# A change to a kernel

A Trainium2 kernel in Tile for eight cores. Each change is traced through the code before it is run; then its result is given, and at the end why.

## The inputs

From the reference program:

~~~python
kernel_name = 'mk_metaformer_d2_conv_nchw128_f904db'
~~~

The reference program's inputs, by name, type and shape, before any split over the cores:

~~~text
x: bfloat16 [32, 128, 32, 32]
L0_conv_gamma: bfloat16 [128]
L0_conv_beta: bfloat16 [128]
L0_conv_w_in: bfloat16 [256, 128]
L0_conv_b_in: bfloat16 [256]
L0_conv_w_ih: bfloat16 [512, 256]
L0_conv_b_ih: bfloat16 [512]
L0_conv_w_hh: bfloat16 [512, 512]
L0_conv_b_hh: bfloat16 [512]
L0_conv_w_out: bfloat16 [128, 512]
L0_conv_b_out: bfloat16 [128]
L0_ffn_router_w: bfloat16 [128, 8]
L0_ffn_router_b: bfloat16 [8]
L0_ffn_expert_w: bfloat16 [8, 128, 128]
L0_ffn_expert_b: bfloat16 [8, 128]
L1_conv_kernel: bfloat16 [128, 9, 1, 128]
L1_conv_bias: bfloat16 [128]
L1_ffn_W: bfloat16 [128, 128]
L1_ffn_V: bfloat16 [128, 128]
L1_ffn_gamma: bfloat16 [128]
L1_ffn_beta: bfloat16 [128]
~~~

## The kernel

This version passes the check below.

~~~python
from contextlib import ExitStack
import concourse.bass as bass
from concourse import mybir
from concourse.libnrt import PhysicalAddress, get_dma_mask_from_physical, logical_to_physical_core_id
from concourse.masks import make_identity
F32, F16, BF = mybir.dt.float32, mybir.dt.float16, mybir.dt.bfloat16
I32 = mybir.dt.int32
AF = mybir.ActivationFunctionType
ALU = mybir.AluOpType
AX = mybir.AxisListType
PSUM = bass.MemoryType.PSUM
GROUPS = [list(range(8))]
WARM = 28
WARM1 = 6
WARM_PE = 36
LATE = range(4, 8)
L, NC_ = 64, 64
TOL = 2.0 ** -7
SM = dict(gamma=0, beta=1, b_in=2, b_ih=4, b_hh=8, b_out=12, cb=13, g1=14, b1=15)
def input_shard_spec():
    return {"x": (("core_a", "core_b", "hbm"), None, None, None)}
def kernel(tc, ins, outs):
    nc = tc.nc
    mm, act, dve, pool = nc.tensor.matmul, nc.scalar.activation, nc.vector, nc.gpsimd
    out = outs[0]
    with tc.tile_pool(name="keep", bufs=1) as kp, tc.tile_pool(name="wk", bufs=2) as wk, \
            tc.tile_pool(name="pr", bufs=2, space=PSUM) as pr, tc.tile_pool(name="pw", bufs=4, space=PSUM) as pw:
        rnn_scope = ExitStack()
        rn = rnn_scope.enter_context(tc.tile_pool(name="rnn", bufs=1))
        dr = rnn_scope.enter_context(tc.tile_pool(name="dr", bufs=3, space=bass.MemoryType.DRAM))
        pre_scope = ExitStack()
        pre = pre_scope.enter_context(tc.tile_pool(name="pre", bufs=1))
        wide = [False, 0]
        def ps(long=False):
            if wide[0]:
                if long:
                    return pr.tile([128, 512], F32, name="accA")
                wide[1] += 1
                if wide[1] % 3 == 0:
                    return pr.tile([128, 512], F32, name="accB")
            return pw.tile([128, 512], F32, name="w")
        x_sb = kp.tile([128, 4096], BF, name="x_sb")
        for i in range(4):
            (nc.sync, nc.scalar)[i % 2].dma_start(out=x_sb[:, i * 1024:(i + 1) * 1024], in_=ins["x"][i].rearrange("c h w -> c (h w)"))
        idf = kp.tile([128, 128], F32, name="idf")
        make_identity(nc, idf[:])
        win_r = pre.tile([128, 2, 128], BF, name="win_r")
        nc.sync.dma_start(out=win_r[:], in_=ins["L0_conv_w_in"].rearrange("(m p) k -> p m k", p=128))
        wih_r = pre.tile([128, 4, 256], BF, name="wih_r")
        nc.scalar.dma_start(out=wih_r[:], in_=ins["L0_conv_w_ih"].rearrange("(m p) k -> p m k", p=128))
        wbig = pre.tile([128, 4, 512], BF, name="wbig")
        nc.sync.dma_start(out=wbig[:], in_=ins["L0_conv_w_hh"].rearrange("(m p) k -> p m k", p=128))
        smb = kp.tile([128, 16], BF, name="smb")
        for n_, (key, name, n) in enumerate((
                ("gamma", "L0_conv_gamma", 1), ("beta", "L0_conv_beta", 1), ("b_in", "L0_conv_b_in", 2),
                ("b_ih", "L0_conv_b_ih", 4), ("b_hh", "L0_conv_b_hh", 4), ("b_out", "L0_conv_b_out", 1),
                ("cb", "L1_conv_bias", 1), ("g1", "L1_ffn_gamma", 1), ("b1", "L1_ffn_beta", 1))):
            nc.sync.dma_start(out=smb[:, SM[key]:SM[key] + n], in_=ins[name].rearrange("(j p) -> p j", p=128))
        wout_r = kp.tile([128, 512], BF, name="wout_r")
        nc.sync.dma_start(out=wout_r[:], in_=ins["L0_conv_w_out"][:, :])
        rw = kp.tile([128, 8], BF, name="rw")
        nc.sync.dma_start(out=rw[:], in_=ins["L0_ffn_router_w"][:, :])
        rb1 = kp.tile([1, 8], BF, name="rb1")
        nc.sync.dma_start(out=rb1[:], in_=ins["L0_ffn_router_b"].rearrange("(o e) -> o e", o=1))
        ew = kp.tile([128, 8, 128], BF, name="ew")
        nc.sync.dma_start(out=ew[:], in_=ins["L0_ffn_expert_w"].rearrange("e d c -> d e c"))
        eb = kp.tile([128, 128], BF, name="eb")
        pool.memset(eb[:], 0.0)
        nc.sync.dma_start(out=eb[8:16, :], in_=ins["L0_ffn_expert_b"][:, :])
        ck = kp.tile([128, 9, 128], BF, name="ck")
        nc.sync.dma_start(out=ck[:], in_=ins["L1_conv_kernel"].rearrange("c k o d -> c (k o) d"))
        w1r = kp.tile([128, 128], BF, name="w1r")
        nc.sync.dma_start(out=w1r[:], in_=ins["L1_ffn_W"][:, :])
        v1r = kp.tile([128, 128], BF, name="v1r")
        nc.sync.dma_start(out=v1r[:], in_=ins["L1_ffn_V"][:, :])
        tch = kp.tile([128, 1], F32, name="tch")
        dve.memset(tch[:], 1.0)
        act(tch[:], tch[:], AF.Sqrt)
        one = kp.tile([128, 128], BF, name="one")
        dve.memset(one[:], 1.0)
        onef = kp.tile([128, 1], F32, name="onef")
        dve.memset(onef[:], 1.0)
        avg = kp.tile([128, 1], BF, name="avg")
        dve.memset(avg[:], 1.0 / 128)
        eps6 = kp.tile([128, 1], F32, name="eps6")
        dve.memset(eps6[:], 1e-6)
        nh = kp.tile([128, 32], F32, name="nh")
        dve.memset(nh[:], -0.5)
        idb = kp.tile([128, 128], BF, name="idb")
        idh = kp.tile([128, 128], F16, name="idh")
        cen = kp.tile([128, 128], BF, name="cen")
        dve.tensor_scalar(out=cen[:], in0=idf[:], scalar1=1.0 / 128, scalar2=None, op0=ALU.subtract)
        cenf = kp.tile([128, 128], F32, name="cenf")
        dve.tensor_scalar(out=cenf[:], in0=idf[:], scalar1=1.0 / 128, scalar2=None, op0=ALU.subtract)
        dve.tensor_copy(idb[:], idf[:])
        dve.tensor_copy(idh[:], idf[:])
        rbp = kp.tile([128, 4, 8], F32, name="rbp")
        for e in range(8):
            pool.memset(rbp[:, :, e:e + 1], -1e-6 * e)
        xg = rn.tile([128, 64, 4, 66], F16, name="xg")
        pool.memset(xg[:, :, :, 0:2], 0.0)
        gt = [kp.tile([128, 512], F16, name=f"gt{i}") for i in range(4)]
        for i in range(4):
            pool.memset(gt[i][:], 0.0)
        def center(xs, n, stat_rhs=None):
            pc = ps()
            mm(pc[:, 0:n], lhsT=cen[:], rhs=xs, start=True, stop=True)
            xc = wk.tile([128, 512], F16, name="xc", bufs=4)
            act(xc[:, 0:n], pc[:, 0:n], AF.Copy)
            yield 1
            sq = wk.tile([128, 512], BF, name="sq")
            act(sq[:, 0:n], pc[:, 0:n], AF.Square)
            yield 1
            pl = ps()
            plv = pl[:, 0:64].rearrange("p (j e) -> p j e", j=4)
            for j in range(n // 128):
                if stat_rhs is not None:
                    mm(plv[:, j, 0:8], lhsT=xc[:, j * 128:(j + 1) * 128], rhs=stat_rhs, start=True, stop=True)
                mm(plv[:, j, 8:9], lhsT=sq[:, j * 128:(j + 1) * 128], rhs=avg[:], start=True, stop=True)
            return xc, plv
        def rstd(plv, n, eps, dt):
            v = wk.tile([128, 4], F32, name="v4", bufs=4)
            j = n // 128
            act(v[:, 0:j], plv[:, 0:j, 8], AF.Copy, bias=eps)
            r = wk.tile([128, 4], dt, name="r4" + ("h" if dt == F16 else "f"), bufs=4)
            pool.tensor_tensor(out=r[:, 0:j], in0=v[:, 0:j], in1=nh[:, 0:j], op=ALU.pow)
            return r
        def spread(r, n=512, pr_=None):
            if pr_ is None:
                pr_ = ps()
            for j in range(n // 128):
                mm(pr_[:, j * 128:(j + 1) * 128], lhsT=r[:, j:j + 1].broadcast_to([128, 128]), rhs=idh[:], start=True, stop=True)
            return pr_
        ln0 = rn.tile([128, 64, 64], F16, name="ln0")
        sq0 = pre.tile([128, 8, 512], BF, name="sq0")
        r0 = kp.tile([128, 32], F16, name="r0")
        s0 = kp.tile([128, 32], F32, name="s0")
        bsum = kp.tile([128, 2, 8], F32, name="bsum")
        whh = kp.tile([128, 4, 512], BF, name="whh")
        wih = kp.tile([128, 2, 512], BF, name="wih")
        wou = kp.tile([128, 4, 128], BF, name="wou")
        win = kp.tile([128, 256], F32, name="win")
        wv1 = kp.tile([128, 2, 128], BF, name="wv1")
        w1T, v1T = wv1[:, 0, :], wv1[:, 1, :]
        pl0 = [pr.tile([128, 16], F32, name="accA"), pr.tile([128, 16], F32, name="accB")]
        dm = pr.tile([128, 128], F32, name="accB")
        def warm(k):
            for _ in range(k):
                mm(dm[:], lhsT=one[:], rhs=one[:], start=True, stop=True)
        def win_transpose():
            p = ps()
            for m in range(2):
                mm(p[:, m * 128:(m + 1) * 128], lhsT=win_r[:, m, :], rhs=idb[:], start=True, stop=True)
            dve.tensor_copy(win[:], p[:, 0:256])
        def transpose(w, k):
            p = ps()
            for m in range(4):
                mm(p[:, m * 128:(m + 1) * 128], lhsT=w[:, m, k * 128:(k + 1) * 128], rhs=idb[:], start=True, stop=True)
            return p
        def sqrts(h):
            sl = slice(16 * h, 16 * h + 16)
            act(s0[:, sl], pl0[h][:], AF.Sqrt, bias=eps6[:])
            with nc.allow_low_precision("fp16 is enough for a scale"):
                dve.reciprocal(out=r0[:, sl], in_=s0[:, sl])
        def variance(j):
            pc = ps()
            mm(pc[:], lhsT=cen[:], rhs=x_sb[:, j * 512:(j + 1) * 512], start=True, stop=True)
            act(sq0[:, j], pc[:], AF.Square)
        def varsum(j):
            for i in range(4):
                c = 4 * (j % 4) + i
                mm(pl0[j // 4][:, c:c + 1], lhsT=sq0[:, j, i * 128:(i + 1) * 128], rhs=avg[:], start=True, stop=True)
        def scale(j):
            pr_ = spread(r0[:, 4 * j:4 * j + 4])
            dve.scalar_tensor_tensor(out=ln0[:, :, 8 * j:8 * (j + 1)].rearrange("c p k -> c k p"),
                                     in0=pr_[:].rearrange("c (k p) -> c k p", p=64), scalar=1.0,
                                     in1=x_sb[:, j * 512:(j + 1) * 512].rearrange("c (k p) -> c k p", p=64),
                                     op0=ALU.mult, op1=ALU.mult, accum_out=bsum[:, 0, j:j + 1])
        def square(j):
            pc = ps()
            mm(pc[:], lhsT=cen[:], rhs=ln0[:, :, 8 * j:8 * j + 8], start=True, stop=True)
            jq = wk.tile([128, 512], BF, name="jk")
            act(jq[:], pc[:], AF.Square, accum_out=bsum[:, 1, j:j + 1])
        ENG = {mybir.EngineType.PE, mybir.EngineType.Activation, mybir.EngineType.DVE}
        order = ExitStack()
        order.enter_context(tc.manual_schedule(engines=ENG))
        warm(24)
        variance(0)
        variance(1)
        for j in range(2, 8):
            varsum(j - 2)
            variance(j)
            if j == 5:
                win_transpose()
                sqrts(0)
            warm(4)
        scale(0)
        scale(1)
        varsum(6)
        varsum(7)
        sqrts(1)
        for j in range(2, 8):
            scale(j)
            square(j - 2)
        square(6)
        square(7)
        psm = ps()
        mm(psm[:, 0:8], lhsT=cenf[:], rhs=bsum[:, 0, :], start=True, stop=True)
        part0 = kp.tile([128, 2], F32, name="part0")
        dve.tensor_reduce(out=part0[:, 0:1], in_=psm[:, 0:8], axis=AX.X, op=ALU.add)
        dve.tensor_reduce(out=part0[:, 1:2], in_=bsum[:, 1, :], axis=AX.X, op=ALU.add)
        sm = kp.tile([128, 16], F32, name="sm")
        dve.tensor_copy(sm[:], smb[:])
        bg = kp.tile([128, 4], F32, name="bg")
        dve.tensor_tensor(out=bg[:], in0=sm[:, 4:8], in1=sm[:, 8:12], op=ALU.add)
        for k in range(2):
            act(wih[:, k, :], transpose(wih_r, k)[:], AF.Copy)
        for k in range(2):
            act(whh[:, k, :], transpose(wbig, k)[:], AF.Copy)
        pw2 = transpose(wbig, 2)
        warm(24)
        act(tch[:], tch[:], AF.Tanh)
        def allreduce(part, tag, k=2):
            every = kp.tile([128, 8, k], F32, name="every" + tag)
            tot = kp.tile([128, k], F32, name="tot" + tag)
            with tc.collective(replica_groups=GROUPS, shared_outs=[every[:]], sems=1) as cc:
                (recv,) = cc.sems
                inc = cc.remote_dma_broadcast_einops(every[:], part[:], remote_sem=recv, repeat="R p f -> S p R f")
                cc.wait_inc(recv, inc, acquire=[every[:]])
            dve.tensor_reduce(out=tot[:], in_=every[:].rearrange("p r f -> p f r"), axis=AX.X, op=ALU.add)
            return tot
        def bn_affine(s1, s2, g, b, tag, now=None):
            mv = kp.tile([128, 6], F32, name="mv" + tag)
            n = 1.0 / 32768
            dve.scalar_tensor_tensor(out=mv[:, 2:3], in0=s1, scalar=n * n, in1=s1, op0=ALU.mult, op1=ALU.mult)
            dve.scalar_tensor_tensor(out=mv[:, 2:3], in0=s2, scalar=n, in1=mv[:, 2:3], op0=ALU.mult, op1=ALU.subtract)
            dve.tensor_scalar(out=mv[:, 2:3], in0=mv[:, 2:3], scalar1=0.0, scalar2=1e-5, op0=ALU.max, op1=ALU.add)
            pool.tensor_tensor(out=mv[:, 1:2], in0=mv[:, 2:3], in1=nh[:, 0:1], op=ALU.pow)
            if now:
                now(mv[:, 1:2])
            dve.tensor_scalar(out=mv[:, 4:5], in0=s1, scalar1=-n, scalar2=None, op0=ALU.mult)
            dve.tensor_tensor(out=mv[:, 3:4], in0=mv[:, 1:2], in1=g, op=ALU.mult)
            dve.scalar_tensor_tensor(out=mv[:, 5:6], in0=mv[:, 4:5], scalar=mv[:, 3:4], in1=b, op0=ALU.mult, op1=ALU.add)
            return mv[:, 3:4], mv[:, 5:6]
        wg = kp.tile([128, 256], F32, name="wg")
        dve.tensor_scalar(out=wg[:], in0=win[:], scalar1=sm[:, 0:1], scalar2=None, op0=ALU.mult)
        tot0 = allreduce(part0, "0")
        wa = kp.tile([128, 256], F16, name="wa")
        wz = kp.tile([128, 256], F16, name="wz")
        def weights0(r):
            dve.tensor_copy(whh[:, 2, :], pw2[:])
            dve.tensor_scalar(out=wa[:], in0=wg[:], scalar1=r, scalar2=None, op0=ALU.mult)
            pz0 = ps()
            mm(pz0[:, 0:256], lhsT=cen[:], rhs=wa[:], start=True, stop=True)
            act(wz[:, 0:128], pz0[:, 0:128], AF.Copy)
            act(wz[:, 128:256], pz0[:, 128:256], AF.Copy)
        a0, c0 = bn_affine(tot0[:, 0:1], tot0[:, 1:2], sm[:, 0:1], sm[:, 1:2], "0", weights0)
        pb = ps()
        for m in range(2):
            mm(pb[:, m:m + 1], lhsT=win[:, m * 128:(m + 1) * 128], rhs=c0, start=True, stop=True)
        bz = kp.tile([128, 2], F32, name="bz")
        dve.tensor_tensor(out=bz[:], in0=pb[:, 0:2], in1=sm[:, 2:4], op=ALU.add)
        dve.tensor_copy(whh[:, 3, :], transpose(wbig, 3)[:])
        def misc():
            p = ps()
            for k in range(4):
                mm(p[:, k * 128:(k + 1) * 128], lhsT=wout_r[:, k * 128:(k + 1) * 128], rhs=idb[:], start=True, stop=True)
            dve.tensor_copy(wou[:].rearrange("p a b -> p (a b)"), p[:])
            yield 1
            p = ps()
            mm(p[:, 256:384], lhsT=w1r[:], rhs=idb[:], start=True, stop=True)
            mm(p[:, 384:512], lhsT=v1r[:], rhs=idb[:], start=True, stop=True)
            dve.tensor_copy(wv1[:].rearrange("p a b -> p (a b)"), p[:, 256:512])
            yield 1
            prb = ps()
            mm(prb[:, 0:8], lhsT=one[0:1, :], rhs=rb1[:], start=True, stop=True)
            dve.tensor_tensor(out=rbp[:], in0=rbp[:], in1=prb[:, None, 0:8].broadcast_to([128, 4, 8]), op=ALU.add)
            yield 1
            pvv = ps()
            mm(pvv[:, 0:128], lhsT=v1r[:], rhs=v1r[:], start=True, stop=True)
            vab = wk.tile([128, 128], F32, name="vab")
            vrs = kp.tile([128, 1], F32, name="vrs")
            act(vab[:], pvv[:, 0:128], AF.Abs, accum_out=vrs[:])
            dve.tensor_scalar(out=bad[:, 0:1], in0=vrs[:], scalar1=1.21, scalar2=None, op0=ALU.is_gt)
        flg = kp.tile([1, 1], I32, name="flg")
        bad = kp.tile([128, 2], F32, name="bad")
        order.close()
        pre_scope.close()
        rn2 = rnn_scope.enter_context(tc.tile_pool(name="rnn2", bufs=1, reuse_waits="tile"))
        HA = rn2.tile([128, L, 2, NC_], F16, name="HA")
        HB = rn2.tile([128, L, 2, NC_], F16, name="HB")
        t2 = kp.tile([128, L, NC_], F16, name="t2")
        ln = kp.tile([128, L, NC_], F16, name="ln")
        order = ExitStack()
        order.enter_context(tc.manual_schedule(engines=ENG))
        hwA = [kp.tile([128, 2, NC_], F16, name=f"hwA{i}") for i in range(2)]
        hwB = [kp.tile([128, 2, NC_], F16, name=f"hwB{i}") for i in range(2)]
        def gates(p0, np_):
            n = 64 * np_
            inp = wk.tile([128, 2, 512], F16, name="inp")
            for m in range(2):
                pz = ps()
                mm(pz[:, 0:n], lhsT=wz[:, m * 128:(m + 1) * 128], rhs=ln0[:, p0:p0 + np_, :], start=True, stop=True)
                th = wk.tile([128, 512], F32, name="th")
                act(th[:, 0:n], pz[:, 0:n], AF.Tanh, bias=bz[:, m:m + 1])
                dve.scalar_tensor_tensor(out=inp[:, m, 0:n], in0=pz[:, 0:n], scalar=bz[:, m:m + 1], in1=th[:, 0:n],
                                         op0=ALU.add, op1=ALU.subtract)
                yield m + 1
            for m in range(4):
                pg = ps()
                for k in range(2):
                    mm(pg[:, 0:n], lhsT=wih[:, k, m * 128:(m + 1) * 128], rhs=inp[:, k, 0:n], start=k == 0, stop=k == 1)
                dst = xg[:, p0:p0 + np_, m, 2:66]
                src = pg[:, 0:n].rearrange("c (p k) -> c p k", p=np_)
                if m % 2 == 0:
                    act(dst, src, AF.Identity, bias=bg[:, m:m + 1])
                else:
                    dve.tensor_scalar(out=dst, in0=src, scalar1=bg[:, m:m + 1], scalar2=None, op0=ALU.add)
                if m % 2:
                    yield 1
        def step(p, shift, hin, hout):
            o = 1 if shift else 2
            g = xg[:, p, :, o:o + NC_]
            if hin is None:
                act(hout[0], g[:, 0:2, :], AF.Tanh)
                act(hout[1], g[:, 2:4, :], AF.Tanh)
                return
            acc = [pr.tile([128, 2, NC_], F32, name="accA"), pr.tile([128, 2, NC_], F32, name="accB")]
            for s in range(2):
                mm(acc[s][:], lhsT=idh[:], rhs=g[:, 2 * s:2 * s + 2, :], start=True, stop=False, skip_group_check=True)
            def w(k, m, last=False):
                mm(acc[m // 2][:, m % 2, :], lhsT=whh[:, k, m * 128:(m + 1) * 128], rhs=hin[k // 2][:, k % 2, :],
                   start=False, stop=last, skip_group_check=True)
            for k in range(2):
                for m in range(4):
                    w(k, m)
            for s in range(2):
                for k in (2, 3):
                    for m in (2 * s, 2 * s + 1):
                        w(k, m, k == 3)
                act(hout[s], acc[s][:], AF.Tanh)
        def post(p0, np_, by_dma, ig):
            P = slice(p0, p0 + np_)
            n, nj = 64 * np_, np_ // 2
            po = ps()
            for k in range(4):
                h = (HA if k < 2 else HB)[:, P, k % 2, :]
                mm(po[:, 0:n], lhsT=wou[:, k, :], rhs=h, start=k == 0, stop=k == 3)
                if k == 1:
                    yield 1
            t = wk.tile([128, 512], F16, name="t", bufs=4)
            dve.scalar_tensor_tensor(out=t[:, 0:n].rearrange("c (p k) -> c p k", p=np_), in0=po[:, 0:n].rearrange("c (p k) -> c p k", p=np_),
                                     scalar=sm[:, 12:13], in1=x_sb[:].rearrange("c (k p) -> c p k", p=L)[:, P, :],
                                     op0=ALU.add, op1=ALU.add)
            yield 2
            xc, plv = yield from center(t[:, 0:n], n, rw[:])
            rs = rstd(plv, n, 1e-5, F32)
            yield 2
            J = slice(0, nj)
            lg = wk.tile([128, 4, 8], F32, name="lg")
            dve.tensor_tensor(out=lg[:, J], in0=plv[:, J, 0:8], in1=rs[:, J, None].broadcast_to([128, nj, 8]), op=ALU.mult)
            dve.tensor_tensor(out=lg[:, J], in0=lg[:, J], in1=rbp[:, J], op=ALU.add)
            m8 = wk.tile([128, 4, 8], F32, name="m8")
            for j in range(nj):
                dve.max(m8[:, j, :], lg[:, j, :])
            s2 = wk.tile([128, 4, 1], F32, name="s2")
            dve.tensor_tensor(out=s2[:, J], in0=m8[:, J, 0:1], in1=m8[:, J, 1:2], op=ALU.add)
            u = wk.tile([128, 4, 8], F32, name="u")
            dve.scalar_tensor_tensor(out=u[:, J], in0=lg[:, J], scalar=2.0, in1=s2[:, J].broadcast_to([128, nj, 8]), op0=ALU.mult, op1=ALU.subtract)
            mk = wk.tile([128, 4, 8], F32, name="mk")
            dve.tensor_tensor(out=mk[:, J], in0=lg[:, J], in1=m8[:, J, 1:2].broadcast_to([128, nj, 8]), op=ALU.is_ge)
            mr = wk.tile([128, 4, 8], F32, name="mr")
            dve.tensor_tensor(out=mr[:, J], in0=mk[:, J], in1=rs[:, J, None].broadcast_to([128, nj, 8]), op=ALU.mult)
            yield 2
            act(u[:, J], u[:, J], AF.Sigmoid)
            gg = wk.tile([128, 4, 16], F16, name="gg", bufs=3)
            dve.tensor_tensor(out=gg[:, J, 0:8], in0=mr[:, J], in1=u[:, J], op=ALU.mult)
            dve.tensor_tensor(out=gg[:, J, 8:16], in0=mk[:, J], in1=u[:, J], op=ALU.mult)
            yield 2
            g16 = gt[ig]
            pt = ps()
            for j in range(nj):
                mm(pt[0:16, j * 128:(j + 1) * 128], lhsT=gg[:, j, :], rhs=idh[:], start=True, stop=True)
            act(g16[0:16, 0:n], pt[0:16, 0:n], AF.Copy)
            ga = wk.tile([128, 8, 512], F16, name="ga")
            for k, e in enumerate(by_dma):
                (nc.sync, nc.gpsimd)[k % 4 == 3].dma_start(out=ga[:, e, 0:n], in_=g16[e:e + 1, None, 0:n].broadcast_to([1, 128, n]))
            if len(by_dma) == 8:
                yield 4
            pes = [wk.tile([128, 512], F16, name=f"pe{e}") for e in range(8)]
            def experts(py, es, first=False):
                if first:
                    mm(py[:, 0:n], lhsT=eb[:], rhs=g16[:, 0:n], start=True, stop=False)
                for e in es:
                    mm(py[:, 0:n], lhsT=ew[:, e, :], rhs=pes[e][:, 0:n], start=False, stop=e == 7)
            py = None
            for e in range(0, 8, 2):
                pgs = []
                for e_ in (e, e + 1):
                    if e_ in by_dma:
                        g_ = ga[:, e_, 0:n]
                    else:
                        pg = ps()
                        for j in range(nj):
                            mm(pg[:, j * 128:(j + 1) * 128], lhsT=gg[:, j, e_:e_ + 1].broadcast_to([128, 128]), rhs=idh[:],
                               start=True, stop=True)
                        g_ = pg[:, 0:n]
                        if e_ % 2:
                            act(ga[:, e_, 0:n], g_, AF.Copy)
                            g_ = ga[:, e_, 0:n]
                    pgs.append(g_)
                for e_, g_ in zip((e, e + 1), pgs):
                    dve.tensor_tensor(out=pes[e_][:, 0:n], in0=g_, in1=xc[:, 0:n], op=ALU.mult)
                yield 1
                if e == 2:
                    py = ps(True)
                if e >= 2:
                    experts(py, (e - 2, e - 1), e == 2)
            experts(py, (6, 7))
            t2b = t2[:, P, :].rearrange("c p k -> c (p k)")
            dve.tensor_tensor(out=t2b, in0=py[:, 0:n], in1=t[:, 0:n], op=ALU.add)
            yield 2
            xc2, plv2 = yield from center(t2b, n)
            r2 = rstd(plv2, n, 1e-6, F16)
            yield 2
            pr2 = spread(r2, n)
            dve.tensor_tensor(out=ln[:, P, :].rearrange("c p k -> c (p k)"), in0=pr2[:, 0:n], in1=xc2[:, 0:n], op=ALU.mult)
        BLOCKS = {8: (0, 0), 16: (8, 1), 24: (16, 2), 32: (24, 3), 40: (32, 0), 48: (40, 1), 56: (48, 2), 60: (56, 3), 64: (60, 0)}
        slots = {}
        def run(gen, slot, at_most=None):
            slots.setdefault(slot, []).append(gen)
        def flush(slot):
            for gen in slots.pop(slot, ()):
                wait = next(gen, -1)
                if wait != -1:
                    run(gen, slot + (wait or 1))
        def zero_first(h):
            dve.memset(h.rearrange("p a (i k) -> p a i k", k=16)[:, :, :, 0:1], 0.0)
        g = gates(36, 2)
        next(g), next(g)
        warm(16)
        for _ in g:
            pass
        def first():
            for p0, np_, wait in ((38, 2, 0), (40, 4, 1), (44, 4, 2)):
                g = gates(p0, np_)
                next(g), next(g)
                yield wait
                next(g)
                if wait:
                    yield 1
                next(g)
                if p0 != 40:
                    yield 1
        f = first()
        next(f)
        run(f, 0)
        for p0, np_, at in ((48, 8, 6), (56, 8, 10), (0, 8, 14), (8, 8, 18), (16, 8, 23), (24, 8, 28), (32, 4, 34)):
            run(gates(p0, np_), at)
        run(misc(), 15)
        hin = None
        for i in range(WARM):
            hout = (hwA[i % 2][:], hwB[i % 2][:])
            step(L - WARM + i, True, hin, hout)
            hin = hout
            flush(i)
        h0 = (kp.tile([128, 2, NC_], F16, name="h0A"), kp.tile([128, 2, NC_], F16, name="h0B"))
        for s in range(2):
            dve.tensor_copy(h0[s][:], hin[s])
            zero_first(h0[s][:])
        guess = hin
        hin = (h0[0][:], h0[1][:])
        for p_ in range(L):
            hout = (HA[:, p_, :, :], HB[:, p_, :, :])
            step(p_, False, hin, hout)
            hin = hout
            if p_ + 1 in BLOCKS:
                b = BLOCKS[p_ + 1]
                run(post(b[0], p_ + 1 - b[0], range(8) if b[0] < 56 else LATE, b[1]), WARM + p_)
            if p_ < L - 1:
                flush(WARM + p_)
        order.close()
        wide[0] = True
        for i in range(WARM + L - 1, max(slots) + 60):
            flush(i)
        assert not slots
        wide[0] = False
        cbr = kp.tile([128, 128], BF, name="cbr")
        pool.memset(cbr[:], 0.0)
        nc.sync.dma_start(out=cbr[0:1, :], in_=ins["L1_conv_bias"].rearrange("(o c) -> o c", o=1))
        cin = [[kp.tile([128, 2, 40], BF, name=f"cin{g}{i}") for i in range(2)] for g in range(2)]
        for g in range(2):
            for i in range(2):
                pool.memset(cin[g][i][:], 0.0)
        x2 = kp.tile([128, 4, 1024], F16, name="x2")
        wxp = kp.tile([128, 4, 8 + 1024], F16, name="wxp")
        pool.memset(wxp[:, :, 0:8], 0.0)
        TAILS = {3: (0, 4), 7: (4, 4), 11: (8, 4), 15: (12, 4), 19: (16, 4), 23: (20, 4), **{r: (r - 1, 2) for r in (25, 27, 29, 31)}}
        w1s = kp.tile([128, len(TAILS)], F32, name="w1s")
        w2s = kp.tile([128, len(TAILS)], F32, name="w2s")
        def row(a, g, r):
            i = slice(2 * g, 2 * g + 2) if g is not None else slice(0, 4)
            return a[:, 32 * (r % 2):32 * (r % 2) + 32, :].rearrange("c p (i k) -> c i k p", k=16)[:, i, r // 2, :]
        ended = [0]
        xls = []
        def tail(r, nr, ib):
            n, last = 128 * nr, r >= 28
            pc = ps()
            mm(pc[:, 0:n], lhsT=cen[:], rhs=x2[:, :, r * 32:(r + nr) * 32], start=True, stop=True)
            xc = wk.tile([128, 512], F16, name="xc", bufs=4)
            sq = wk.tile([128, 512], BF, name="sq")
            if last:
                act(sq[:, 0:n], pc[:, 0:n], AF.Square)
                dve.tensor_copy(xc[:, 0:n], pc[:, 0:n])
            else:
                act(xc[:, 0:n], pc[:, 0:n], AF.Copy)
                yield 1
                act(sq[:, 0:n], pc[:, 0:n], AF.Square)
            yield 2
            pl = ps()[:, 0:64] if nr == 4 else pc[:, 256:320]
            plv = pl.rearrange("p (j e) -> p j e", j=4)
            for j in range(nr):
                mm(plv[:, j, 8:9], lhsT=sq[:, j * 128:(j + 1) * 128], rhs=avg[:], start=True, stop=True)
            rs = rstd(plv, n, 1e-5, F16)
            yield 3
            pr_ = spread(rs, n, None if nr == 4 else pc)
            yield 1
            xl = wk.tile([128, 512], F16, name="xl", bufs=5)
            xls.append(xl)
            for h in range(0, n, 256):
                dve.tensor_tensor(out=xl[:, h:h + 256], in0=pr_[:, h:h + 256], in1=xc[:, h:h + 256], op=ALU.mult)
                yield 1
            yield 1
            ended[0] += ended[0] > 0
            pq = pr.tile([128, 512], F32, name=("accA", "accB")[ended[0] % 2]) if ended[0] else ps()
            mm(pq[:, 0:n], lhsT=w1T, rhs=xl[:, 0:n], start=True, stop=True)
            wx, pqv = wxp[:, :, 8 + r * 32:8 + (r + nr) * 32], pq[:, 0:n].rearrange("c (i t) -> c i t", i=4)
            if r >= 16:
                dve.tensor_scalar(out=wx, in0=pqv, scalar1=1.0, scalar2=0.0, op0=ALU.mult, op1=ALU.add, accum_out=w1s[:, ib:ib + 1])
            else:
                act(wx, pqv, AF.Copy, accum_out=w1s[:, ib:ib + 1])
            yield 4 if r in (16, 20) else 1
            jk = wk.tile([128, 512], BF, name="jk")
            act(jk[:, 0:n], pq[:, 0:n], AF.Square, accum_out=w2s[:, ib:ib + 1])
        def conv():
            with tc.manual_schedule(engines=ENG):
                for g in range(2):
                    dve.tensor_copy(cin[g][0][:, :, 4:36], row(ln, g, 0))
                for r in range(32):
                    pcv = [pr.tile([128, 2, 32], F32, name="accA" if g == 0 else "accB") for g in range(2)]
                    y = wk.tile([128, 4, 32], F16, name="y", bufs=6)
                    for g in range(2):
                        mm(pcv[g][:], lhsT=cbr[:], rhs=one[:, 0:64], start=True, stop=False)
                        for k in range(9):
                            mm(pcv[g][:], lhsT=ck[:, k, :], rhs=cin[g][r % 2][:, :, k:k + 32], start=False, stop=k == 8)
                        if r < 31:
                            dve.scalar_tensor_tensor(out=cin[g][(r + 1) % 2][:, :, 4:36], in0=pcv[g][:], scalar=0.0,
                                                     in1=row(ln, g, r + 1), op0=ALU.max, op1=ALU.add)
                        act(y[:, 2 * g:2 * g + 2, :], pcv[g][:], AF.Relu)
                    pool.tensor_tensor(out=x2[:, :, r * 32:(r + 1) * 32], in0=row(t2, None, r), in1=y[:], op=ALU.add)
                    if r in TAILS:
                        run(tail(*TAILS[r], list(TAILS).index(r)), r + (r < 30) + (r < 28))
                    if r < 31:
                        flush(r)
            ended[0] = 1
            for r in range(31, max(slots) + 20):
                flush(r)
            assert not slots
        slots = {}
        conv()
        df = kp.tile([128, 2, 2, NC_ - 1], F16, name="df")
        vm = kp.tile([128, 1], F32, name="vm")
        for s in range(2):
            dve.tensor_tensor(out=df[:, s], in0=guess[s][:, :, 1:NC_], in1=hin[s][:, :, 0:NC_ - 1], op=ALU.subtract)
        dve.tensor_reduce(out=vm[:], in_=df[:].rearrange("p a b c -> p (a b c)"), axis=AX.X, op=ALU.max, apply_absolute_value=True)
        dve.tensor_scalar(out=bad[:, 1:2], in0=vm[:], scalar1=TOL, scalar2=None, op0=ALU.is_le)
        dve.tensor_scalar(out=bad[:, 1:2], in0=bad[:, 1:2], scalar1=0.5, scalar2=None, op0=ALU.is_lt)
        ys = [kp.tile([128, 128], F16, name=f"ys{i}") for i in range(4)]
        for i in range(4):
            pool.memset(ys[i][:], 0.0)
        yw = [[kp.tile([128, 128], F16, name=f"yw{i}{j}") for j in range(2)] for i in range(4)]
        def vin(i, p, shift):
            o = (0 if shift else 8) + p
            pa = pr.tile([128, 128], F32, name="accA" if i == 0 else "accB") if i < 2 else ps()[:, 0:128]
            mm(pa[:], lhsT=idh[:], rhs=wxp[:, i, o:o + 1017:8], start=True, stop=False)
            return pa
        def vstep(pa, yin, yout):
            mm(pa[:], lhsT=v1T, rhs=yin, start=False, stop=True)
            act(yout, pa[:], AF.Sigmoid)
        def chain(i, ym, outb):
            cur = ys[i][:]
            steps = [(p, True) for p in range(8 - WARM1, 8)] + [(p, False) for p in range(8)]
            pa = vin(i, *steps[0])
            yield
            for n_, (p, shift) in enumerate(steps):
                y = yw[i][p % 2][:] if shift else ym[i][:, p, :]
                vstep(pa, cur, y)
                cur = y
                if p == 7 and shift:
                    dve.memset(cur[:, 0:1], 0.0)
                yield
                if n_ + 1 < len(steps):
                    pa = vin(i, *steps[n_ + 1])
                if not shift:
                    dve.tensor_tensor(out=outb[i][:, p::8], in0=x2[:, i, p::8], in1=cur, op=ALU.add)
                yield
        def norm1(tag):
            part1 = kp.tile([128, 3], F32, name="part1" + tag)
            dve.tensor_reduce(out=part1[:, 0:1], in_=w1s[:], axis=AX.X, op=ALU.add)
            dve.tensor_reduce(out=part1[:, 1:2], in_=w2s[:], axis=AX.X, op=ALU.add)
            dve.tensor_tensor(out=part1[:, 2:3], in0=bad[:, 0:1], in1=bad[:, 1:2], op=ALU.add)
            tot1 = allreduce(part1, "1" + tag, 3)
            a1, c1 = bn_affine(tot1[:, 0:1], tot1[:, 1:2], sm[:, 14:15], sm[:, 15:16], "1" + tag)
            for i in range(4):
                dve.tensor_scalar(out=wxp[:, i, 8:], in0=wxp[:, i, 8:], scalar1=a1, scalar2=c1, op0=ALU.mult, op1=ALU.add)
            return tot1
        dst = out.rearrange("(r i) c h w -> i c r (h w)", i=4)
        rnn_scope.close()
        with tc.tile_pool(name="l1", bufs=1) as l1:
            tot1 = norm1("")
            ym = [l1.tile([128, 8, 128], F16, name=f"ym{i}") for i in range(4)]
            outb = [l1.tile([128, 1024], BF, name=f"outb{i}") for i in range(4)]
            with tc.manual_schedule(engines={mybir.EngineType.PE, mybir.EngineType.Activation}):
                chains = [chain(i, ym, outb) for i in range(4)]
                pd = ps()
                for _ in range(WARM_PE):
                    mm(pd[:, 0:128], lhsT=w1T, rhs=xls[-1][:, 0:128], start=True, stop=True)
                next(chains[0]), next(chains[1])
                n_ = 0
                while chains:
                    at = chains[:2] + (chains[2 + n_ % 2:3 + n_ % 2] if n_ else [])
                    if n_ in (1, 2):
                        next(at[-1])
                    n_ += 1
                    for half in range(2):
                        for c_ in at:
                            if next(c_, -1) == -1 and c_ in chains:
                                chains.remove(c_)
                pf = ps()
                mm(pf[0:1, 0:1], lhsT=tot1[:, 2:3], rhs=onef[:], start=True, stop=True)
            dve.tensor_scalar(out=flg[:], in0=pf[0:1, 0:1], scalar1=0.5, scalar2=None, op0=ALU.is_gt)
            order = ExitStack()
            order.enter_context(tc.manual_schedule(engines={mybir.EngineType.SP, mybir.EngineType.Pool}))
            ev = [l1.tile([128, 7, 1024], BF, name=f"ev{i}") for i in range(4)]
            hear = l1.tile([128, 8, 2], F32, name="hear")
            pieces = [(i, p, p + n_) for i, n_ in ((0, 32), (1, 64), (2, 64), (3, 64)) for p in range(0, 128, n_)]
            pieces[2:4] = [(0, 64, 128)]
            nsem = len(pieces)
            with tc.collective(replica_groups=GROUPS, shared_outs=[e_[:] for e_ in ev] + [hear[:]], sems=nsem + 1) as cc:
                inc = cc.remote_dma_broadcast_einops(hear[:], bad[:], remote_sem=cc.sems[nsem], repeat="R p f -> S p R f")
                for arm in tc.SwitchCoreId([mybir.EngineType.Pool, mybir.EngineType.SP], n=128):
                    me, chip = arm.logical % 8, arm.logical - arm.logical % 8
                    cores = [PhysicalAddress.from_phys(logical_to_physical_core_id(chip + r, 0)) for r in range(8)]
                    masks = [get_dma_mask_from_physical(c_.phys, cores[0].phys) if r else 0 for r, c_ in enumerate(cores)]
                    if me:
                        for k, (i, p, q_) in enumerate(pieces):
                            cc.remote_dma(ev[i][p:q_, me - 1, :], outb[i][p:q_, :], remote_sem=cc.sems[k], pid=cores[0].pnc,
                                          routing_id=cores[0].rid, dma_engine_mask=masks[me])
                    else:
                        cc.wait_entry_barrier(synchronizes=[])
                        for k, (i, p, q_) in enumerate(pieces):
                            for o in {0: (0, 1), 5: (2, 3)}.get(k, ()):
                                (nc.sync, nc.gpsimd)[o % 2].dma_start(out=dst[o][:, 0, :], in_=outb[o][:])
                            cc.wait_inc(cc.sems[k], sum(m_.bit_count() for m_ in masks), acquire=[ev[i][p:q_]])
                            nc.sync.dma_start(out=dst[i][p:q_, 1:8, :], in_=ev[i][p:q_])
                cc.wait_inc(cc.sems[nsem], inc, acquire=[hear[:]])
        redo = nc.values_load(flg[:], min_val=0, max_val=1)
        order.close()
        with tc.If(redo > 0, preferred_fallthrough_block=False):
            with tc.tile_pool(name="fb", bufs=1) as fb:
                xg = fb.tile([128, 64, 4, 66], F16, name="xg2")
                pool.memset(xg[:, :, :, 0:2], 0.0)
                ln0 = fb.tile([128, 64, 64], F16, name="ln02")
                HA = fb.tile([128, L, 2, NC_], F16, name="HA2")
                HB = fb.tile([128, L, 2, NC_], F16, name="HB2")
                for j in range(8):
                    scale(j)
                for q_ in range(8):
                    for _ in gates(8 * q_, 8):
                        pass
                for s_ in range(2):
                    dve.memset((HA, HB)[s_][:, L - 1, :, :], 0.0)
                with tc.For_i(0, 16, 1):
                    for s_ in range(2):
                        dve.tensor_copy(h0[s_][:, :, 1:NC_], (HA, HB)[s_][:, L - 1, :, 0:NC_ - 1])
                        zero_first(h0[s_][:])
                    cur = (h0[0][:], h0[1][:])
                    for p_ in range(L):
                        ho = (HA[:, p_, :, :], HB[:, p_, :, :])
                        step(p_, False, cur, ho)
                        cur = ho
                for b in range(8):
                    for _ in post(8 * b, 8, (), b % 4):
                        pass
                conv()
            norm1("f")
            with tc.tile_pool(name="l1f", bufs=1) as l1:
                ym = [l1.tile([128, 8, 128], F16, name="ymf")] * 4
                outb = [l1.tile([128, 1024], BF, name=f"outbf{i}") for i in range(4)]
                ev = [l1.tile([128, 8, 1024], BF, name=f"evf{i}") for i in range(4)]
                for i in range(4):
                    with tc.For_i(0, 127, 1):
                        cur = ys[i][:]
                        for p_ in range(8):
                            vstep(vin(i, p_, False), cur, ym[i][:, p_, :])
                            cur = ym[i][:, p_, :]
                        dve.tensor_copy(ys[i][:, 1:128], ym[i][:, 7, 0:127])
                    dve.tensor_copy(yw[i][0][:, 1:128], ym[i][:, 7 - WARM1, 0:127])
                    dve.memset(yw[i][0][:, 0:1], 0.0)
                    dve.tensor_copy(ys[i][:], yw[i][0][:])
                    for _ in chain(i, ym, outb):
                        pass
                with tc.collective(replica_groups=GROUPS, shared_outs=[e_[:] for e_ in ev], sems=4) as cc:
                    incs = [cc.remote_dma_broadcast_einops(ev[i][:], outb[i][:], remote_sem=cc.sems[i], repeat="R p f -> S p R f")
                            for i in range(4)]
                    for i in range(4):
                        cc.wait_inc(cc.sems[i], incs[i], acquire=[ev[i][:]])
                for i in range(4):
                    nc.sync.dma_start(out=dst[i], in_=ev[i][:])
~~~

## The check

Each version is built for the chip and then run in the instruction-level simulator with its race detector on. The run must end, and the outputs must be finite and agree with the reference within bounds. A version can fail by a data race, a semaphore race, a deadlock, NaN or inf, wrong values, a read of memory that it has not written, or a refusal by the build. The simulator fills memory that was never written with NaN and refuses most reads of bytes that still belong to an earlier tile. Tile gives a tile its slot at its first write; tiles of one tag take their slots in the order in which the code first writes them, while other ready work may be reordered; a deadlock over slots is found when the kernel is built.

## Change 1, to the kernel above

~~~diff
--- before.py
+++ after.py
@@ -503,9 +503,12 @@
             return a[:, 32 * (r % 2):32 * (r % 2) + 32, :].rearrange("c p (i k) -> c i k p", k=16)[:, i, r // 2, :]
         ended = [0]
         xls = []
+        def free():
+            ended[0] += ended[0] > 0
+            return pr.tile([128, 512], F32, name=("accA", "accB")[ended[0] % 2]) if ended[0] else ps()
         def tail(r, nr, ib):
             n, last = 128 * nr, r >= 28
-            pc = ps()
+            pc = free()
             mm(pc[:, 0:n], lhsT=cen[:], rhs=x2[:, :, r * 32:(r + nr) * 32], start=True, stop=True)
             xc = wk.tile([128, 512], F16, name="xc", bufs=4)
             sq = wk.tile([128, 512], BF, name="sq")
@@ -531,8 +534,7 @@
                 dve.tensor_tensor(out=xl[:, h:h + 256], in0=pr_[:, h:h + 256], in1=xc[:, h:h + 256], op=ALU.mult)
                 yield 1
             yield 1
-            ended[0] += ended[0] > 0
-            pq = pr.tile([128, 512], F32, name=("accA", "accB")[ended[0] % 2]) if ended[0] else ps()
+            pq = free()
             mm(pq[:, 0:n], lhsT=w1T, rhs=xl[:, 0:n], start=True, stop=True)
             wx, pqv = wxp[:, :, 8 + r * 32:8 + (r + nr) * 32], pq[:, 0:n].rearrange("c (i t) -> c i t", i=4)
             if r >= 16:
@@ -543,6 +545,7 @@
             jk = wk.tile([128, 512], BF, name="jk")
             act(jk[:, 0:n], pq[:, 0:n], AF.Square, accum_out=w2s[:, ib:ib + 1])
         def conv():
+            ended[0] = 0
             with tc.manual_schedule(engines=ENG):
                 for g in range(2):
                     dve.tensor_copy(cin[g][0][:, :, 4:36], row(ln, g, 0))
~~~

### Trace

1. Hunk by hunk.
 - Hunk 1 adds `free()`: the old choice between `pr.tile(... "accA"/"accB")` and `ps()`. `tail`'s `pc = ps()` becomes `pc = free()`. It touches PSUM tags `accA`, `accB`, `w` and the counter `ended[0]`.
 - Hunk 2 replaces the two lines making `pq` with `pq = free()`.
 - Hunk 3 adds `ended[0] = 0` on entry to `conv()`, which is called in the main path and in the fallback.

2. Which tails see a nonzero counter? `ended[0] = 1` is set after the 32 rows, before `flush(31)`. Start slots are `r + (r < 30) + (r < 28)`. Key 3 starts at 5, 19 at 21, 23 at 25, 25 at 27, 27 at 29, 29 at 30 and 31 at 31. So only the last tail, `(30, 2)`, takes `pc` from `pr`. Every earlier `pc` is still `ps()`, in the same order as before.

3. Timelines from the yields. Below, T16 means the tail with r=16.
 - T16 starts at 21: squares 22, sums 24, spread 27, halves 28 and 29, `pq` 31, last square 35.
 - T20 runs four later: spread 31, `pq` 35, last square 39.
 - T24: `pc` 27, spread 33, `xl` 34, `pq` 36, square 37.
 - T26: `pc` 29, spread 35, `pq` 38, square 39.
 - T28 (last form): `pc` 30, spread 35, `pq` 38, square 39.
 - T30: `pc` 31, sums 33, spread 36, `xl` 37, `pq` 39, square 40.

4. Tags after the change. In slot 31 the list holds T20 (appended at 28), T16 (at 30), then T30 (run at r=31). T20's spread is `ps()`. T16's `pq` raises the counter to 2, `accA`. T30's `pc` makes it 3, `accB`. Then T20 `pq` is 4, A; T24 is 5, B; T26 is 6, A; T28 is 7, B; T30 `pq` is 8, A.

5. Can `accA` (two slots) jam? The sequence is conv r30, r31, T16 (31–35), T20 (35–39), T26 (38–39), T30 (39–40). T26 follows T16's last read at 35. T30 needs T20 or T26 gone. In slot 39 T20 was appended at 35, so its square is emitted first, ahead of T30's matmul. Each third tile therefore follows the releasing read in code order.

6. Can `accB` jam, now that it holds a long-lived `pc`? The sequence is conv r30, r31, T30 `pc` (31–37), T24 `pq` (36–37), T28 `pq` (38). T28 comes after both T30's multiply into `xl` and T24's square. T30's `pc` itself waits for the Relu of an older conv row, which takes no data from a tail and is written ahead of all of T30's work. No cycle forms, even with free reordering, since T30's chain up to its `xl` multiply needs nothing from T28's `pq`.

7. Is pressure on `w` worse? Live at slot 31 are T24, T26 and T28 `pc` plus T20's spread: four. The old T30 `pc` was a fifth and had to wait. One request is removed and none added on the main path.

8. Are the operands sound in the new bank? T30's `pc` is `[128, 512]` F32, one whole 2 KiB bank. Columns 0:256 receive the centring result, 256:320 the sums view, and `spread(rs, n, pc)` rewrites 0:256. Each matmul has `start=True, stop=True`, so none accumulates across. The Trainium skill's PSUM page says `first_mm` clears bits and leaves data, so the earlier columns survive the sums. Only column 8 of each group is read in `plv[:, 0:j, 8]`, and it is written for j=0,1.

9. Can the bank be hit by two engines at once? T30's matmuls, the ScalarE square and the VectorE copy share it just as when it came from `pw`. The Trainium skill's PSUM page makes same-bank access by two engines an error. Here every access is through one tile with tracked dependencies, and reuse of the bank passes through the slot release.

10. Does the fallback break? After the first `conv` the counter stands at 8. Without hunk 3, the fallback's tails would draw A and B amid the `pcv` tiles in the manual order. The reset happens before any tail there, so they start with `ps()` and repeat the main path's tag sequence. `ended` is a list, so the item assignment needs no `nonlocal`. `free` is defined before `tail` and shadows nothing used.

11. What follows `conv`? `vin(0)` takes `accA` after T26 and T30 `pq`, `vin(1)` takes `accB` after T28. Both releases are squares already emitted, independent of the chains. A manual-order wait there ends.

12. Forecast: the riskiest new access is T30's `pc` in `accB` against T24's and T28's `pq`. It closes at the `xl` multiply of slot 37, emitted before T28's matmul at 38. Nothing traced leads to a failure, so the version should pass.

Verdict before the run: it passes the check (chance of passing: 90 in 100).

### Result

The version passed the check.

## Why change 1 passed

A near version deadlocked:

~~~text
concourse.bass_interp.DeadlockException: Deadlock detected!
Tile accA_10639 (needed by I-10642, InstMatmult from kernel.py::555) is waiting for a slot of tag 'accA' (without tag= or offset=, a tile's tag is its name) of pool 'pr' (bufs=2); all of that tag's slots are held by accA_10555, accA_10633.
If the tiles on a line above must be live at the same time, raise bufs= for their tag or give some of them another tag.
Core 0, ins I-10643, InstMatmult from kernel.py::557 deadlocked waiting for instruction I-10642, InstMatmult from kernel.py::555 to start in instruction I-10643
[cut]
~~~

From that version to this one:

~~~diff
--- before.py
+++ after.py
@@ -546,4 +546,5 @@
             act(jk[:, 0:n], pq[:, 0:n], AF.Square, accum_out=w2s[:, ib:ib + 1])
         def conv():
+            ended[0] = 0
             with tc.manual_schedule(engines=ENG):
                 for g in range(2):
~~~

The change is most fragile on the second call of `conv()`, in the fallback. In the first call, `ended[0] = 1` comes after the `with tc.manual_schedule(engines=ENG)` block, so only the last tail's `pc` uses `pr`, in the freely scheduled drain. The seven `free()` calls of that drain take the counter from 1 to 8.

`ended[0] = 0` sends the fallback's tails back to `ps()` while its rows run. Without it they draw `accA` and `accB` inside the fixed order. Counting from 8, the `(24, 2)` tail draws 18 and the `(26, 2)` tail draws 20, both `accA`, in slots 27 and 29. A two-row tail keeps `pc` until its `xl` multiply, in slots 34 and 36. Row 30 then needs `accA` for `pcv[0]`, but those multiplies come only in the drain, and they depend on tail work of slot 30 that the fixed order puts after that row's matmuls.

The message fits: `InstMatmult from kernel.py::555`, by the hunk's numbering the `cbr` matmul, waits for `accA`, and `accA_10555` and `accA_10633` hold both slots. By that count they are those two `pc` tiles; the message itself does not name their tails. The rule is from the message: two slots per tag of `pr`.

On a chip. No chip run of this version is shown, and a pass in the simulator leaves that open.

The trace in hindsight. The forecast was right. Step 10 decided it: it saw that "the fallback's tails would draw A and B amid the `pcv` tiles in the manual order" without the reset. It stopped before counting the jam: draws 18 and 20 both fall on `accA` before row 30. Step 4 is false in one place: it swaps T26 and T28. The `(28, 2)` tail is put in slot 30 during row 29, before `flush(29)` moves the `(26, 2)` tail there, so it stays ahead: in slot 38 T28's `pq` is 6, `accA`, and T26's is 7, `accB`. Steps 5, 6, 11 and 12 carry the swap; both tails take `pq` in slot 38 and square it in slot 39, so their conclusions hold. The recount gives the same slots in step 3, the same final count of 8 in step 4, and four live `w` tiles in step 7. The result settles the doubts of steps 5 and 6 over `accA` and `accB`, and the reset in step 10. Step 12 ranked T30's `pc` as riskiest; the near run shows the reset line carries the greater risk.

To carry over. When a change puts a longer-lived tile on a tag chosen by a mutable counter, check the counter's value on every later call of the routine, and count that tag's live tiles against its slots inside any fixed issue order.
